# A change to a kernel

A Trainium2 kernel in Tile. Each change is traced through the code before it is run; then its result is given, and at the end why.

## The reference

~~~python
import numpy as np
import jax
import jax.numpy as jnp
def _softmax(x, axis=-1):
    return jax.nn.softmax(x, axis=axis)
def _gelu(x):
    return jax.nn.gelu(x, approximate=True)
def _silu(x):
    return jax.nn.silu(x)
def _sigmoid(x):
    return jax.nn.sigmoid(x)
def _layernorm(x, axis=-1, eps=1e-05):
    m = jnp.mean(x, axis=axis, keepdims=True)
    v = jnp.var(x, axis=axis, keepdims=True)
    return (x - m) / jnp.sqrt(v + eps)
def _scatter_add(tgt, idx, src, axis=0):
    return tgt.at[idx].add(src)
def _segment_sum(src, seg, n):
    return jax.ops.segment_sum(src, seg, n)
kernel_name = 'mk_flamingo_gated_d1_seqx_r4_d4e787'
def setup_inputs(seed: int=0):
    np.random.seed(seed)
    _w = jnp.asarray
    def _rec_inputs():
        import jax
        import jax.numpy as jnp
        _rk = jax.random.key(seed)
        x = 7.22e-05 + 1 * jax.random.normal(jax.random.fold_in(_rk, 1), (4, 512, 512), jnp.float32)
        _lenS = 512 - jax.random.randint(jax.random.fold_in(_rk, 7), (4,), 0, max(1, 512 // 4) + 1, jnp.int32)
        _lenS2 = 64 - jax.random.randint(jax.random.fold_in(_rk, 8), (4,), 0, max(1, 64 // 4) + 1, jnp.int32)
        _ctx_512P = jax.random.normal(jax.random.fold_in(_rk, 11), (4, 16, 128), jnp.float32)
        _ctx_512c = jax.random.dirichlet(jax.random.fold_in(_rk, 511), 0.3 * jnp.ones((16,), jnp.float32), (4, 64))
        _ctx_512t = jnp.einsum('bsk,bkd->bsd', _ctx_512c, _ctx_512P)
        _ctx_512t = _ctx_512t * jax.lax.rsqrt(jnp.mean(jnp.square(_ctx_512t)) + 1e-12) * 0.953939
        ctx_512 = -0.000514642 + 1.00011 * (_ctx_512t + 0.3 * jax.random.normal(jax.random.fold_in(_rk, 611), (4, 64, 128), jnp.float32))
        _g = jax.random.normal(jax.random.fold_in(_rk, 9001), (2, 1), jnp.float32)
        _g = jnp.sign(_g) * jnp.maximum(jnp.abs(_g), 1.0) + (_g == 0) * 1.0
        g_xattn = _g[0]
        g_ffn = _g[1]
        return (x, ctx_512, g_xattn, g_ffn)
    x, ctx_512, g_xattn, g_ffn = _rec_inputs()
    def _L0_xattn_setup():
        import jax, jax.numpy as jnp
        import numpy as np
        B, S, H, NH, L = (2, 512, 512, 16, 128)
        HD = H // NH
        key = jax.random.key(seed)
        k1, k2, k3, k4, k5 = jax.random.split(key, 5)
        scale = 0.02
        return {'q': jax.random.normal(k1, (B, S, H), dtype=jnp.float32), 'latent_kv': jax.random.normal(k2, (B, S, L), dtype=jnp.float32), 'Wq': jax.random.normal(k3, (H, H), dtype=jnp.float32) * scale, 'Wkv_expand': jax.random.normal(k4, (2 * H, L), dtype=jnp.float32) * scale, 'Wout': jax.random.normal(k5, (H, H), dtype=jnp.float32) * scale}
    _L0_xattn_all = _L0_xattn_setup()
    _L0_xattn_in = {k: v for k, v in _L0_xattn_all.items() if k in ('Wq', 'Wkv_expand', 'Wout')}
    del _L0_xattn_all
    def _L0_ffn_setup():
        import jax, jax.numpy as jnp
        import numpy as np
        B, S, DIM = (2, 512, 512)
        INTER = 256
        E = 8
        K = 2
        N_SHARED = 1
        ROUTE_SCALE = 1.0
        key = jax.random.key(seed)
        ks = jax.random.split(key, 8)
        s_in = 1.0 / np.sqrt(DIM)
        s_hid = 1.0 / np.sqrt(INTER)
        return {'x': jax.random.normal(ks[0], (B, S, DIM), dtype=jnp.float32), 'gate_w': jax.random.normal(ks[1], (E, DIM), dtype=jnp.float32) * s_in, 'w1': jax.random.normal(ks[2], (E, INTER, DIM), dtype=jnp.float32) * s_in, 'w2': jax.random.normal(ks[3], (E, DIM, INTER), dtype=jnp.float32) * s_hid, 'w3': jax.random.normal(ks[4], (E, INTER, DIM), dtype=jnp.float32) * s_in, 'ws1': jax.random.normal(ks[5], (N_SHARED * INTER, DIM), dtype=jnp.float32) * s_in, 'ws2': jax.random.normal(ks[6], (DIM, N_SHARED * INTER), dtype=jnp.float32) * s_hid, 'ws3': jax.random.normal(ks[7], (N_SHARED * INTER, DIM), dtype=jnp.float32) * s_in}
    _L0_ffn_all = _L0_ffn_setup()
    _L0_ffn_in = {k: v for k, v in _L0_ffn_all.items() if k in ('gate_w', 'w1', 'w2', 'w3', 'ws1', 'ws2', 'ws3')}
    del _L0_ffn_all
    return {'x': x, 'ctx_512': ctx_512, 'g_xattn': g_xattn, 'g_ffn': g_ffn, 'L0_xattn_Wq': _L0_xattn_in['Wq'], 'L0_xattn_Wkv_expand': _L0_xattn_in['Wkv_expand'], 'L0_xattn_Wout': _L0_xattn_in['Wout'], 'L0_ffn_gate_w': _L0_ffn_in['gate_w'], 'L0_ffn_w1': _L0_ffn_in['w1'], 'L0_ffn_w2': _L0_ffn_in['w2'], 'L0_ffn_w3': _L0_ffn_in['w3'], 'L0_ffn_ws1': _L0_ffn_in['ws1'], 'L0_ffn_ws2': _L0_ffn_in['ws2'], 'L0_ffn_ws3': _L0_ffn_in['ws3']}
def reference(x, ctx_512, g_xattn, g_ffn, L0_xattn_Wq, L0_xattn_Wkv_expand, L0_xattn_Wout, L0_ffn_gate_w, L0_ffn_w1, L0_ffn_w2, L0_ffn_w3, L0_ffn_ws1, L0_ffn_ws2, L0_ffn_ws3):
    import jax
    import jax.numpy as jnp
    def _L0_xattn_ref(q, latent_kv, Wq, Wkv_expand, Wout):
        import jax, jax.numpy as jnp
        import numpy as np
        B, S, H, NH, L = (2, 512, 512, 16, 128)
        HD = H // NH
        b, sq, _ = q.shape
        sk = latent_kv.shape[1]
        qp = q @ Wq.T
        kv = latent_kv @ Wkv_expand.T
        k, v = jnp.split(kv, 2, axis=-1)
        qh = qp.reshape(b, sq, NH, HD).transpose(0, 2, 1, 3)
        kh = k.reshape(b, sk, NH, HD).transpose(0, 2, 1, 3)
        vh = v.reshape(b, sk, NH, HD).transpose(0, 2, 1, 3)
        inv_sqrt_d = 1.0 / jnp.sqrt(jnp.float32(HD))
        scores = jnp.einsum('bhqd,bhkd->bhqk', qh, kh) * inv_sqrt_d
        causal = jnp.tril(jnp.ones((sq, sk), dtype=bool))
        scores = jnp.where(causal, scores, jnp.finfo(scores.dtype).min)
        attn = jax.nn.softmax(scores, axis=-1)
        out = jnp.einsum('bhqk,bhkd->bhqd', attn, vh)
        out = out.transpose(0, 2, 1, 3).reshape(b, sq, H)
        return out @ Wout.T
    def _L0_ffn_ref(x, gate_w, w1, w2, w3, ws1, ws2, ws3):
        import jax, jax.numpy as jnp
        import numpy as np
        B, S, DIM = (2, 512, 512)
        INTER = 256
        E = 8
        K = 2
        N_SHARED = 1
        ROUTE_SCALE = 1.0
        shape = x.shape
        xf = x.reshape(-1, DIM)
        scores = jax.nn.softmax(xf @ gate_w.T, axis=-1)
        weights, idx = jax.lax.top_k(scores, K)
        weights = weights * ROUTE_SCALE
        h = jnp.einsum('td,eid->eti', xf, w1)
        g = jax.nn.silu(h) * jnp.einsum('td,eid->eti', xf, w3)
        eo = jnp.einsum('eti,edi->etd', g, w2)
        comb = jnp.einsum('tke,tk->te', jax.nn.one_hot(idx, E, dtype=xf.dtype), weights)
        y = jnp.einsum('etd,te->td', eo, comb)
        z = jax.nn.silu(xf @ ws1.T) * (xf @ ws3.T) @ ws2.T
        return (y + z).reshape(shape)
    x = x + jnp.tanh(g_xattn[0]) * _L0_xattn_ref(_layernorm(x, axis=-1), ctx_512, L0_xattn_Wq, L0_xattn_Wkv_expand, L0_xattn_Wout)
    x = x + jnp.tanh(g_ffn[0]) * _L0_ffn_ref(_layernorm(x, axis=-1), L0_ffn_gate_w, L0_ffn_w1, L0_ffn_w2, L0_ffn_w3, L0_ffn_ws1, L0_ffn_ws2, L0_ffn_ws3)
    return x
_drawn_inputs = setup_inputs
def setup_inputs(seed=0):
    import zlib
    import numpy as np
    out = dict(_drawn_inputs(seed))
    spreads = {}
    factors = {'L0_xattn_Wq': 8.0}
    for name, (base, spread) in spreads.items():
        noise = np.random.default_rng([zlib.crc32(name.encode()), seed]).standard_normal(out[name].shape)
        drawn = base * np.exp(spread * noise) if base else spread * noise
        out[name] = jnp.asarray(drawn.astype(out[name].dtype))
    for name, factor in factors.items():
        out[name] = (out[name] * factor).astype(out[name].dtype)
    return out
~~~

## The kernel

This version passes the check below.

~~~python
import math
from contextlib import ExitStack
import concourse.bass as bass
import concourse.tile as tile
from concourse import mybir
from concourse.bass import ts
from concourse.masks import make_identity
from concourse._compat import with_exitstack
F32 = mybir.dt.float32
AF = mybir.ActivationFunctionType
ALU = mybir.AluOpType
AX = mybir.AxisListType
P = 128
B, S, D = 4, 512, 512
SK, L = 64, 128
NH, HD = 16, 32
NE, FF = 8, 256
DC = D // P
QT = S // P
NT = B * QT
FC = FF // P
HC = P // HD
NPAIR = NH // 2
EPS = 1e-5
NEG = -3.0e38
PSUM = bass.MemoryType.PSUM
@with_exitstack
def gated_cross_attention_moe(
    ctx: ExitStack,
    tc: tile.TileContext,
    x: bass.AP,
    ctx_t: bass.AP,
    g_xattn: bass.AP,
    g_ffn: bass.AP,
    wq: bass.AP,
    wkv: bass.AP,
    wo: bass.AP,
    gate_w: bass.AP,
    w13: bass.AP,
    w2: bass.AP,
    out: bass.AP,
):
    nc = tc.nc
    const = ctx.enter_context(tc.tile_pool(name="const", bufs=1))
    small = ctx.enter_context(tc.tile_pool(name="small", bufs=2))
    wpool = ctx.enter_context(tc.tile_pool(name="wpool", bufs=2))
    ps_big = ctx.enter_context(tc.tile_pool(name="ps_big", bufs=2, space=PSUM))
    ps_mm = ctx.enter_context(tc.tile_pool(name="ps_mm", bufs=4, space=PSUM))
    xs = [const.tile([P, QT, D], F32, name=f"x{b}") for b in range(B)]
    x2t = [const.tile([P, DC, S], F32, name=f"x2t{b}") for b in range(B)]
    comb = [const.tile([P, QT, NE], F32, name=f"comb{b}") for b in range(B)]
    rstd1 = [const.tile([P, QT, 1], F32, name=f"rstd1_{b}") for b in range(B)]
    mv1 = [const.tile([P, QT, 2], F32, name=f"mv1_{b}") for b in range(B)]
    gate_sb = const.tile([P, DC, NE], F32, name="gate_sb")
    tg_x = const.tile([P, 1], F32, name="tg_x")
    tg_f = const.tile([P, 1], F32, name="tg_f")
    ident = const.tile([P, P], F32, name="ident")
    make_identity(nc, ident)
    mask = const.tile([P, 1, SK], F32, name="mask")
    nc.gpsimd.memset(mask, 0.0)
    nc.gpsimd.affine_select(
        out=mask[:, 0, :], in_=mask[:, 0, :], compare_op=ALU.is_ge, fill=NEG,
        base=0, pattern=[[-1, SK]], channel_multiplier=1,
    )
    rank_i = const.tile([P, NE], mybir.dt.int32, name="rank_i")
    nc.gpsimd.iota(rank_i, pattern=[[-1, NE]], base=NE, channel_multiplier=0)
    rank = const.tile([P, 1, NE], F32, name="rank")
    nc.vector.tensor_copy(rank[:, 0, :], rank_i)
    def load_expert(e):
        w13_sb = wpool.tile([P, 2, DC, FF], F32, tag="w13", name=f"w13_{e}")
        w2_sb = wpool.tile([P, FC, D], F32, tag="w2", name=f"w2_{e}")
        nc.sync.dma_start(out=w13_sb, in_=w13[e])
        nc.sync.dma_start(out=w2_sb, in_=w2[e])
        return w13_sb, w2_sb
    def layernorm_stats(b, mv, rstd):
        st = small.tile([P, QT, 6], F32, tag="st", name="st")
        for t in range(QT):
            nc.vector.bn_stats(st[:, t, :], xs[b][:, t, :])
            nc.vector.bn_aggr(mv[:, t, :], st[:, t, :])
        ve = small.tile([P, QT, 1], F32, tag="ve", name="ve")
        nc.vector.tensor_scalar(ve, mv[:, :, 1:2], EPS, None, ALU.add)
        sd = small.tile([P, QT, 1], F32, tag="sd", name="sd")
        nc.scalar.activation(sd, ve, AF.Sqrt)
        r = small.tile([P, QT, 1], F32, tag="r", name="r")
        nc.vector.reciprocal(r, sd)
        c = small.tile([P, QT, 1], F32, tag="c", name="c")
        nc.vector.tensor_tensor(c, r, r, ALU.mult)
        nc.vector.tensor_tensor(c, c, ve, ALU.mult)
        nc.vector.tensor_scalar(c, c, -0.5, 1.5, ALU.mult, ALU.add)
        nc.vector.tensor_tensor(rstd, r, c, ALU.mult)
    def normalize_transpose(pool, b, t, mv, rstd, dst):
        xn = pool.tile([P, D], F32, tag="xn", name="xn")
        nc.vector.tensor_scalar(
            xn, xs[b][:, t, :], mv[:, t, 0:1], rstd[:, t, :], ALU.subtract, ALU.mult
        )
        pt = ps_mm.tile([P, DC, P], F32, tag="mm", name="pt")
        for c in range(DC):
            nc.tensor.transpose(pt[:, c, :], xn[:, ts(c, P)], ident)
        nc.scalar.copy(dst[:, :, ts(t, P)], pt)
    with ExitStack() as attn:
        aw = attn.enter_context(tc.tile_pool(name="aw", bufs=1))
        ab = attn.enter_context(tc.tile_pool(name="ab", bufs=1))
        a2 = attn.enter_context(tc.tile_pool(name="a2", bufs=2))
        a3 = attn.enter_context(tc.tile_pool(name="a3", bufs=3))
        wq_sb = aw.tile([P, DC, D], F32, name="wq_sb")
        wkv_sb = aw.tile([L, 2 * D], F32, name="wkv_sb")
        wo_sb = aw.tile([P, DC, D], F32, name="wo_sb")
        ctx_sb = aw.tile([L, B, 2, SK], F32, name="ctx_sb")
        for t in range(QT):
            nc.sync.dma_start(out=xs[0][:, t, :], in_=x[ts(t, P), :])
        nc.sync.dma_start(out=wq_sb, in_=wq)
        for r in range(2):
            nc.scalar.dma_start(out=ctx_sb[:, :, r, :], in_=ctx_t)
        nc.scalar.dma_start(out=wkv_sb, in_=wkv)
        nc.scalar.dma_start(out=tg_x, in_=g_xattn.partition_broadcast(P))
        nc.scalar.dma_start(out=tg_f, in_=g_ffn.partition_broadcast(P))
        for b in range(1, B):
            nc.sync.dma_start(
                out=xs[b], in_=x[ts(b, S), :].rearrange("(t p) d -> p t d", p=P)
            )
        nc.sync.dma_start(out=wo_sb, in_=wo)
        nc.sync.dma_start(out=gate_sb, in_=gate_w)
        weights = {e: load_expert(e) for e in range(2)}
        kbd = [aw.tile([P, DC, HC, SK], F32, name=f"kbd{i}") for i in range(2)]
        vbd = [aw.tile([P, DC, 2, P], F32, name=f"vbd{i}") for i in range(2)]
        for i in range(2):
            nc.gpsimd.memset(kbd[i], 0.0)
            nc.gpsimd.memset(vbd[i], 0.0)
        def project_q(xt, qt, chunks):
            for c in chunks:
                pq = ps_mm.tile([P, S], F32, tag="mm", name="pq")
                for k in range(DC):
                    nc.tensor.matmul(
                        pq, wq_sb[:, k, ts(c, P)], xt[:, k, :],
                        start=(k == 0), stop=(k == DC - 1),
                    )
                nc.scalar.copy(qt[:, c, :], pq)
        def project_kv(b):
            kb, vb = kbd[b % 2], vbd[b % 2]
            pk = ps_mm.tile([P, DC, SK], F32, tag="mm", name="pk")
            for c in range(DC):
                nc.tensor.matmul(
                    pk[:, c, :], wkv_sb[:, ts(c, P)], ctx_sb[:, b, 0, :], start=True, stop=True
                )
            for h in range(HC):
                r = slice(h * HD, (h + 1) * HD)
                nc.vector.tensor_copy(kb[r, :, h, :], pk[r, :, :])
            pv = ps_mm.tile([P, DC, 2, 2, HD], F32, tag="mm", name="pv")
            nc.tensor.matmul(
                pv.rearrange("p c i j d -> p (c i j d)"),
                ctx_sb[:, b, :, :].rearrange("p r k -> p (r k)"),
                wkv_sb[:, D : 2 * D], start=True, stop=True,
            )
            for i in range(2):
                for j in range(2):
                    r = slice(j * SK, (j + 1) * SK)
                    col = (2 * i + j) * HD
                    nc.vector.tensor_copy(vb[r, :, i, col : col + HD], pv[r, :, i, j, :])
        def scores(b, t, qt):
            psc = ps_big.tile([P, NH, SK], F32, tag="big", name="psc")
            for c in range(DC):
                nc.tensor.matmul(
                    psc[:, ts(c, HC), :], qt[:, c, ts(t, P)],
                    kbd[b % 2][:, c, :, :], start=True, stop=True,
                )
            pr = a3.tile([P, NH, SK], F32, tag="pr", name="pr")
            src = psc
            if t == 0:
                nc.vector.tensor_tensor(pr, psc, mask.broadcast_to([P, NH, SK]), ALU.add)
                src = pr
            mx = small.tile([P, NH, 1], F32, tag="mx", name="mx")
            nc.vector.tensor_reduce(mx, src, AX.X, ALU.max)
            nc.vector.tensor_tensor(pr, src, mx.broadcast_to([P, NH, SK]), ALU.subtract)
            nc.scalar.activation(pr, pr, AF.Exp, scale=1.0 / math.sqrt(HD))
            return pr
        def probabilities(pr):
            sm = small.tile([P, NH, 1], F32, tag="sm", name="sm")
            nc.vector.tensor_reduce(sm, pr, AX.X, ALU.add)
            rs = small.tile([P, NH, 1], F32, tag="rs", name="rs")
            nc.vector.reciprocal(rs, sm)
            nc.vector.tensor_tensor(pr, pr, rs.broadcast_to([P, NH, SK]), ALU.mult)
        def transpose_p(pr, prt, t):
            flat = pr.rearrange("p h k -> p (h k)")
            for half in range(2):
                pp = ps_mm.tile([P, NPAIR // 2, P], F32, tag="mm", name="pp")
                for i in range(NPAIR // 2):
                    nc.tensor.transpose(
                        pp[:, i, :], flat[:, ts(half * (NPAIR // 2) + i, P)], ident
                    )
                nc.scalar.copy(prt[:, ts(half, NPAIR // 2), ts(t, P)], pp)
        def attend(b, prt):
            at = ab.tile([P, DC, S], F32, tag="at", name="at")
            for c in range(DC):
                po = ps_mm.tile([P, S], F32, tag="mm", name="po")
                for i in range(2):
                    nc.tensor.matmul(
                        po, vbd[b % 2][:, c, i, :], prt[:, 2 * c + i, :],
                        start=(i == 0), stop=(i == 1),
                    )
                nc.scalar.copy(at[:, c, :], po)
            for t in range(QT):
                pd = ps_mm.tile([P, D], F32, tag="mm", name="pd")
                for c in range(DC):
                    nc.tensor.matmul(
                        pd, at[:, c, ts(t, P)], wo_sb[:, c, :],
                        start=(c == 0), stop=(c == DC - 1),
                    )
                nc.vector.scalar_tensor_tensor(
                    xs[b][:, t, :], pd, tg_x, xs[b][:, t, :], ALU.mult, ALU.add
                )
        def route(b):
            pl = ps_mm.tile([P, QT, NE], F32, tag="mm", name="pl")
            for t in range(QT):
                for k in range(DC):
                    nc.tensor.matmul(
                        pl[:, t, :], x2t[b][:, k, ts(t, P)], gate_sb[:, k, :],
                        start=(k == 0), stop=(k == DC - 1),
                    )
            full = [P, QT, NE]
            def wide(name):
                return small.tile(full, F32, tag=name, name=name)
            def row(src, op, name):
                r = small.tile([P, QT, 1], F32, tag=name, name=name)
                nc.vector.tensor_reduce(r, src, AX.X, op)
                return r
            def first_largest(v, n):
                m = row(v, ALU.max, f"m{n}")
                hit = wide(f"hit{n}")
                nc.vector.tensor_tensor(hit, v, m.broadcast_to(full), ALU.is_equal)
                nc.vector.tensor_tensor(hit, hit, rank.broadcast_to(full), ALU.mult)
                first = row(hit, ALU.max, f"first{n}")
                nc.vector.tensor_tensor(hit, hit, first.broadcast_to(full), ALU.is_equal)
                return m, hit
            lg = wide("lg")
            nc.vector.tensor_copy(lg, pl)
            m1, hot = first_largest(lg, 0)
            rest = wide("rest")
            nc.vector.scalar_tensor_tensor(rest, hot, NEG, lg, ALU.mult, ALU.add)
            _, hot2 = first_largest(rest, 1)
            nc.vector.tensor_tensor(hot, hot, hot2, ALU.add)
            nc.vector.tensor_tensor(lg, lg, m1.broadcast_to(full), ALU.subtract)
            ex = wide("ex")
            nc.scalar.activation(ex, lg, AF.Exp)
            den = row(ex, ALU.add, "den")
            inv = small.tile([P, QT, 1], F32, tag="inv", name="inv")
            nc.vector.reciprocal(inv, den)
            nc.vector.tensor_tensor(ex, ex, inv.broadcast_to(full), ALU.mult)
            nc.vector.scalar_tensor_tensor(comb[b], ex, tg_f, hot, ALU.mult, ALU.mult)
        def new_xt():
            return ab.tile([P, DC, S], F32, tag="xt", name="xt")
        def new_qt():
            return a2.tile([P, DC, S], F32, tag="qt", name="qt")
        def second_norm(b, mv, rstd):
            for t in range(QT):
                normalize_transpose(a3, b, t, mv, rstd, x2t[b])
        layernorm_stats(0, mv1[0], rstd1[0])
        xt = new_xt()
        for t in range(QT):
            normalize_transpose(a3, 0, t, mv1[0], rstd1[0], xt)
        for b in range(1, B):
            layernorm_stats(b, mv1[b], rstd1[b])
        nc.scalar.activation(tg_x, tg_x, AF.Tanh)
        nc.scalar.activation(tg_f, tg_f, AF.Tanh)
        project_kv(0)
        qt = new_qt()
        project_q(xt, qt, range(DC))
        normed = None
        for b in range(B):
            more = b + 1 < B
            prt = ab.tile([P, NPAIR, S], F32, tag="prt", name="prt")
            p0 = scores(b, 0, qt)
            p1 = scores(b, 1, qt)
            if normed:
                second_norm(*normed)
            probabilities(p0)
            if more:
                xt = new_xt()
                for t in range(QT):
                    normalize_transpose(a3, b + 1, t, mv1[b + 1], rstd1[b + 1], xt)
            transpose_p(p0, prt, 0)
            p2 = scores(b, 2, qt)
            probabilities(p1)
            if more:
                qt_next = new_qt()
                project_q(xt, qt_next, range(0, 2))
            transpose_p(p1, prt, 1)
            p3 = scores(b, 3, qt)
            probabilities(p2)
            if more:
                project_q(xt, qt_next, range(2, DC))
            transpose_p(p2, prt, 2)
            probabilities(p3)
            if normed:
                route(normed[0])
            if more:
                project_kv(b + 1)
                qt = qt_next
            transpose_p(p3, prt, 3)
            attend(b, prt)
            mv2 = small.tile([P, QT, 2], F32, tag="mv2", name="mv2")
            rstd2 = small.tile([P, QT, 1], F32, tag="rstd2", name="rstd2")
            layernorm_stats(b, mv2, rstd2)
            normed = (b, mv2, rstd2)
        second_norm(*normed)
        route(normed[0])
    gp = ctx.enter_context(tc.tile_pool(name="gp", bufs=2))
    def hidden(e, b):
        w13_sb = weights[e][0]
        ph = [ps_big.tile([P, FC, S], F32, tag="big", name=f"ph{w}") for w in range(2)]
        for w in range(2):
            for f in range(FC):
                for k in range(DC):
                    nc.tensor.matmul(
                        ph[w][:, f, :], w13_sb[:, w, k, ts(f, P)], x2t[b][:, k, :],
                        start=(k == 0), stop=(k == DC - 1),
                    )
        sl = gp.tile([P, FC, S], F32, tag="sl", name="sl")
        nc.scalar.activation(sl, ph[0], AF.Silu)
        g = gp.tile([P, FC, S], F32, tag="g", name="g")
        nc.vector.tensor_tensor(g, sl, ph[1], ALU.mult)
        return g
    def down(e, b, g):
        w2_sb = weights[e][1]
        for t in range(QT):
            py = ps_mm.tile([P, D], F32, tag="mm", name="py")
            for f in range(FC):
                nc.tensor.matmul(
                    py, g[:, f, ts(t, P)], w2_sb[:, f, :], start=(f == 0), stop=(f == FC - 1)
                )
            scale = tg_f if e == 0 else comb[b][:, t, e - 1 : e]
            nc.vector.scalar_tensor_tensor(
                xs[b][:, t, :], py, scale, xs[b][:, t, :], ALU.mult, ALU.add
            )
            if e == NE:
                nc.sync.dma_start(out=out[ts(b * QT + t, P), :], in_=xs[b][:, t, :])
    pending = None
    for e in range(1 + NE):
        for b in range(B):
            g = hidden(e, b)
            if pending:
                down(*pending)
                if b == 0 and e + 1 <= NE:
                    weights[e + 1] = load_expert(e + 1)
            pending = (e, b, g)
    down(*pending)
def _laid_out(inputs):
    import numpy as np
    a = {name: np.asarray(v) for name, v in inputs.items()}
    def chunked(w):
        w = np.swapaxes(w, -1, -2)
        w = w.reshape(*w.shape[:-2], w.shape[-2] // P, P, w.shape[-1])
        return np.swapaxes(w, -3, -2)
    def experts(shared, routed):
        return chunked(np.concatenate([shared[None], routed], axis=0))
    w1 = experts(a["L0_ffn_ws1"], a["L0_ffn_w1"])
    w3 = experts(a["L0_ffn_ws3"], a["L0_ffn_w3"])
    return {
        "x": a["x"].reshape(B * S, D),
        "ctx_t": a["ctx_512"].transpose(2, 0, 1),
        "g_xattn": a["g_xattn"],
        "g_ffn": a["g_ffn"],
        "wq": chunked(a["L0_xattn_Wq"]),
        "wkv": a["L0_xattn_Wkv_expand"].T,
        "wo": chunked(a["L0_xattn_Wout"]),
        "gate_w": chunked(a["L0_ffn_gate_w"]),
        "w13": np.stack([w1, w3], axis=2),
        "w2": experts(a["L0_ffn_ws2"], a["L0_ffn_w2"]),
    }
def kernel(**inputs):
    import numpy as np
    import concourse.bacc as bacc
    from concourse.bass_utils import run_bass_kernel_spmd
    nc = bacc.Bacc("TRN2", target_bir_lowering=False, num_devices=1)
    arrays, args = {}, []
    for name, a in _laid_out(inputs).items():
        a = np.ascontiguousarray(a)
        arrays[f"in_{name}_dram"] = a
        args.append(
            nc.dram_tensor(
                f"in_{name}_dram", a.shape, mybir.dt.from_np(a.dtype), kind="ExternalInput"
            ).ap()
        )
    args.append(nc.dram_tensor("out_dram", (B * S, D), F32, kind="ExternalOutput").ap())
    with tile.TileContext(nc) as tc:
        gated_cross_attention_moe(tc, *args)
    r = run_bass_kernel_spmd(nc, [arrays], core_ids=[0])
    return r.results[0]["out_dram"].reshape(B, S, D)
~~~

## The check

Each version is built for the chip and then run in the instruction-level simulator with its race detector on. The run must end, and the outputs must be finite and agree with the reference within bounds. A version can fail by a data race, a semaphore race, a deadlock, NaN or inf, wrong values, a read of memory that it has not written, or a refusal by the build. The simulator fills memory that was never written with NaN and refuses most reads of bytes that still belong to an earlier tile. Tile gives a tile its slot at its first write; tiles of one tag take their slots in the order in which the code first writes them, while other ready work may be reordered; a deadlock over slots is found when the kernel is built.

## Change 1, to the kernel above

~~~diff
--- before.py
+++ after.py
@@ -1,12 +1,15 @@
 import math
 from contextlib import ExitStack
+import numpy as np
 import concourse.bass as bass
 import concourse.tile as tile
 from concourse import mybir
-from concourse.bass import ts
+from concourse.bass import IndirectOffsetOnAxis, ds, ts
+from concourse.bass_types import dram_disjoint_views
 from concourse.masks import make_identity
 from concourse._compat import with_exitstack
 F32 = mybir.dt.float32
+I32 = mybir.dt.int32
 AF = mybir.ActivationFunctionType
 ALU = mybir.AluOpType
 AX = mybir.AxisListType
@@ -21,6 +24,10 @@
 FC = FF // P
 HC = P // HD
 NPAIR = NH // 2
+TOPK = 2
+CAP = B * S
+MAXT = (TOPK * B * S + NE * (P - 1)) // P
+ROWS = NE * CAP + (MAXT - TOPK * B * S // P) * P
 EPS = 1e-5
 NEG = -3.0e38
 PSUM = bass.MemoryType.PSUM
@@ -43,35 +50,52 @@
     nc = tc.nc
     const = ctx.enter_context(tc.tile_pool(name="const", bufs=1))
     small = ctx.enter_context(tc.tile_pool(name="small", bufs=2))
-    wpool = ctx.enter_context(tc.tile_pool(name="wpool", bufs=2))
     ps_big = ctx.enter_context(tc.tile_pool(name="ps_big", bufs=2, space=PSUM))
     ps_mm = ctx.enter_context(tc.tile_pool(name="ps_mm", bufs=4, space=PSUM))
+    dram = ctx.enter_context(tc.tile_pool(name="dram", bufs=1, space=bass.MemoryType.DRAM))
     xs = [const.tile([P, QT, D], F32, name=f"x{b}") for b in range(B)]
-    x2t = [const.tile([P, DC, S], F32, name=f"x2t{b}") for b in range(B)]
-    comb = [const.tile([P, QT, NE], F32, name=f"comb{b}") for b in range(B)]
+    gs = [const.tile([P, FC, S], F32, name=f"gs{b}") for b in range(B)]
     rstd1 = [const.tile([P, QT, 1], F32, name=f"rstd1_{b}") for b in range(B)]
     mv1 = [const.tile([P, QT, 2], F32, name=f"mv1_{b}") for b in range(B)]
+    pos_f = const.tile([P, TOPK, NT, 1], F32, name="pos_f")
+    pos = [const.tile([P, QT, TOPK], I32, name=f"pos{b}") for b in range(B)]
+    back = const.tile([P, TOPK, NT], I32, name="back")
+    wt = [const.tile([P, B, QT, 1], F32, name=f"wt{k}") for k in range(TOPK)]
+    taken = [const.tile([P, NE], F32, name=f"taken{b}") for b in range(B + 1)]
     gate_sb = const.tile([P, DC, NE], F32, name="gate_sb")
     tg_x = const.tile([P, 1], F32, name="tg_x")
     tg_f = const.tile([P, 1], F32, name="tg_f")
+    xg_d = dram.tile([ROWS, D], F32, name="xg_d")
+    yg_d = dram.tile([MAXT * P, D], F32, name="yg_d")
+    xg_w = dram_disjoint_views(xg_d, TOPK * NT)
     ident = const.tile([P, P], F32, name="ident")
     make_identity(nc, ident)
+    ones = const.tile([P, P], F32, name="ones")
+    nc.gpsimd.memset(ones, 1.0)
+    before = const.tile([P, P], F32, name="before")
+    nc.gpsimd.affine_select(
+        out=before, in_=ones, compare_op=ALU.is_gt, fill=0.0,
+        base=0, pattern=[[1, P]], channel_multiplier=-1,
+    )
+    nc.gpsimd.memset(taken[0], 0.0)
     mask = const.tile([P, 1, SK], F32, name="mask")
     nc.gpsimd.memset(mask, 0.0)
     nc.gpsimd.affine_select(
         out=mask[:, 0, :], in_=mask[:, 0, :], compare_op=ALU.is_ge, fill=NEG,
         base=0, pattern=[[-1, SK]], channel_multiplier=1,
     )
-    rank_i = const.tile([P, NE], mybir.dt.int32, name="rank_i")
-    nc.gpsimd.iota(rank_i, pattern=[[-1, NE]], base=NE, channel_multiplier=0)
-    rank = const.tile([P, 1, NE], F32, name="rank")
-    nc.vector.tensor_copy(rank[:, 0, :], rank_i)
-    def load_expert(e):
-        w13_sb = wpool.tile([P, 2, DC, FF], F32, tag="w13", name=f"w13_{e}")
-        w2_sb = wpool.tile([P, FC, D], F32, tag="w2", name=f"w2_{e}")
-        nc.sync.dma_start(out=w13_sb, in_=w13[e])
-        nc.sync.dma_start(out=w2_sb, in_=w2[e])
-        return w13_sb, w2_sb
+    def counting(name, shape, pattern, base=0):
+        n = int(np.prod(shape))
+        i = const.tile([P, n], I32, name=f"{name}_i")
+        nc.gpsimd.iota(i, pattern=pattern, base=base, channel_multiplier=0)
+        f = const.tile([P, *shape], F32, name=name)
+        flat = f if len(shape) == 1 else f.rearrange("p a b -> p (a b)")
+        nc.vector.tensor_copy(flat, i)
+        return f
+    rank = counting("rank", [1, NE], [[-1, NE]], base=NE)
+    region = counting("region", [1, NE], [[CAP, NE]])
+    tile_start = counting("tile_start", [1, CAP // P], [[P, CAP // P]])
+    tile_no = counting("tile_no", [MAXT, 1], [[1, MAXT]])
     def layernorm_stats(b, mv, rstd):
         st = small.tile([P, QT, 6], F32, tag="st", name="st")
         for t in range(QT):
@@ -88,8 +112,7 @@
         nc.vector.tensor_tensor(c, c, ve, ALU.mult)
         nc.vector.tensor_scalar(c, c, -0.5, 1.5, ALU.mult, ALU.add)
         nc.vector.tensor_tensor(rstd, r, c, ALU.mult)
-    def normalize_transpose(pool, b, t, mv, rstd, dst):
-        xn = pool.tile([P, D], F32, tag="xn", name="xn")
+    def normalize_transpose(xn, b, t, mv, rstd, dst):
         nc.vector.tensor_scalar(
             xn, xs[b][:, t, :], mv[:, t, 0:1], rstd[:, t, :], ALU.subtract, ALU.mult
         )
@@ -97,11 +120,15 @@
         for c in range(DC):
             nc.tensor.transpose(pt[:, c, :], xn[:, ts(c, P)], ident)
         nc.scalar.copy(dst[:, :, ts(t, P)], pt)
+    turned = ctx.enter_context(ExitStack())
+    xp = turned.enter_context(tc.tile_pool(name="xp", bufs=1, side="right"))
+    x2t = [xp.tile([P, DC, S], F32, name=f"x2t{b}") for b in range(B)]
     with ExitStack() as attn:
         aw = attn.enter_context(tc.tile_pool(name="aw", bufs=1))
         ab = attn.enter_context(tc.tile_pool(name="ab", bufs=1))
         a2 = attn.enter_context(tc.tile_pool(name="a2", bufs=2))
         a3 = attn.enter_context(tc.tile_pool(name="a3", bufs=3))
+        a4 = attn.enter_context(tc.tile_pool(name="a4", bufs=4))
         wq_sb = aw.tile([P, DC, D], F32, name="wq_sb")
         wkv_sb = aw.tile([L, 2 * D], F32, name="wkv_sb")
         wo_sb = aw.tile([P, DC, D], F32, name="wo_sb")
@@ -120,11 +147,18 @@
             )
         nc.sync.dma_start(out=wo_sb, in_=wo)
         nc.sync.dma_start(out=gate_sb, in_=gate_w)
-        weights = {e: load_expert(e) for e in range(2)}
-        kbd = [aw.tile([P, DC, HC, SK], F32, name=f"kbd{i}") for i in range(2)]
+        zeros = aw.tile([P, 1, D], F32, name="zeros")
+        nc.gpsimd.memset(zeros, 0.0)
+        for lo in range(0, ROWS, CAP):
+            n = min(CAP, ROWS - lo) // P
+            nc.sync.dma_start(
+                out=xg_d[lo : lo + n * P, :].rearrange("(p n) d -> p n d", p=P),
+                in_=zeros.broadcast_to([P, n, D]),
+            )
+        kbd = aw.tile([P, DC, HC, SK], F32, name="kbd")
         vbd = [aw.tile([P, DC, 2, P], F32, name=f"vbd{i}") for i in range(2)]
+        nc.gpsimd.memset(kbd, 0.0)
         for i in range(2):
-            nc.gpsimd.memset(kbd[i], 0.0)
             nc.gpsimd.memset(vbd[i], 0.0)
         def project_q(xt, qt, chunks):
             for c in chunks:
@@ -136,7 +170,7 @@
                     )
                 nc.scalar.copy(qt[:, c, :], pq)
         def project_kv(b):
-            kb, vb = kbd[b % 2], vbd[b % 2]
+            kb, vb = kbd, vbd[b % 2]
             pk = ps_mm.tile([P, DC, SK], F32, tag="mm", name="pk")
             for c in range(DC):
                 nc.tensor.matmul(
@@ -161,7 +195,7 @@
             for c in range(DC):
                 nc.tensor.matmul(
                     psc[:, ts(c, HC), :], qt[:, c, ts(t, P)],
-                    kbd[b % 2][:, c, :, :], start=True, stop=True,
+                    kbd[:, c, :, :], start=True, stop=True,
                 )
             pr = a3.tile([P, NH, SK], F32, tag="pr", name="pr")
             src = psc
@@ -208,7 +242,7 @@
                 nc.vector.scalar_tensor_tensor(
                     xs[b][:, t, :], pd, tg_x, xs[b][:, t, :], ALU.mult, ALU.add
                 )
-        def route(b):
+        def route(b, xn):
             pl = ps_mm.tile([P, QT, NE], F32, tag="mm", name="pl")
             for t in range(QT):
                 for k in range(DC):
@@ -237,26 +271,63 @@
             rest = wide("rest")
             nc.vector.scalar_tensor_tensor(rest, hot, NEG, lg, ALU.mult, ALU.add)
             _, hot2 = first_largest(rest, 1)
-            nc.vector.tensor_tensor(hot, hot, hot2, ALU.add)
+            both = wide("both")
+            nc.vector.tensor_tensor(both, hot, hot2, ALU.add)
+            earlier = wide("earlier")
+            nc.vector.tensor_copy(earlier[:, 0, :], taken[b])
+            for t in range(QT):
+                nc.vector.tensor_tensor(
+                    earlier[:, t + 1, :] if t + 1 < QT else taken[b + 1],
+                    earlier[:, t, :], both[:, t, :], ALU.add,
+                )
+            pr = ps_mm.tile(full, F32, tag="mm", name="pr")
+            flat = "p t e -> p (t e)"
+            nc.tensor.matmul(
+                pr.rearrange(flat), before, both.rearrange(flat), start=True, stop=False
+            )
+            nc.tensor.matmul(
+                pr.rearrange(flat), ones, earlier.rearrange(flat), start=False, stop=True
+            )
+            place = wide("place")
+            nc.vector.tensor_tensor(place, pr, region.broadcast_to(full), ALU.add)
+            for k, h in enumerate((hot, hot2)):
+                at = wide(f"at{k}")
+                nc.vector.tensor_tensor(at, place, h, ALU.mult)
+                where = pos_f[:, k, ts(b, QT), :]
+                nc.vector.tensor_reduce(where, at, AX.X, ALU.add)
+                nc.vector.tensor_copy(pos[b][:, :, k : k + 1], where)
+            for t in range(QT):
+                for k in range(TOPK):
+                    nc.gpsimd.indirect_dma_start(
+                        out=xg_w[TOPK * (b * QT + t) + k],
+                        out_offset=IndirectOffsetOnAxis(ap=pos[b][:, t, k : k + 1], axis=0),
+                        in_=xn[t], in_offset=None,
+                    )
             nc.vector.tensor_tensor(lg, lg, m1.broadcast_to(full), ALU.subtract)
             ex = wide("ex")
             nc.scalar.activation(ex, lg, AF.Exp)
             den = row(ex, ALU.add, "den")
             inv = small.tile([P, QT, 1], F32, tag="inv", name="inv")
             nc.vector.reciprocal(inv, den)
-            nc.vector.tensor_tensor(ex, ex, inv.broadcast_to(full), ALU.mult)
-            nc.vector.scalar_tensor_tensor(comb[b], ex, tg_f, hot, ALU.mult, ALU.mult)
+            nc.vector.tensor_scalar(wt[0][:, b], inv, tg_f, None, ALU.mult)
+            nc.vector.tensor_tensor(ex, ex, hot2, ALU.mult)
+            nc.vector.tensor_tensor(wt[1][:, b], row(ex, ALU.add, "second"), wt[0][:, b], ALU.mult)
         def new_xt():
             return ab.tile([P, DC, S], F32, tag="xt", name="xt")
         def new_qt():
             return a2.tile([P, DC, S], F32, tag="qt", name="qt")
+        def first_norm(b, xt):
+            for t in range(QT):
+                xn = a3.tile([P, D], F32, tag="xn", name="xn")
+                normalize_transpose(xn, b, t, mv1[b], rstd1[b], xt)
         def second_norm(b, mv, rstd):
+            xn = [a4.tile([P, D], F32, tag="xn2", name="xn2") for t in range(QT)]
             for t in range(QT):
-                normalize_transpose(a3, b, t, mv, rstd, x2t[b])
+                normalize_transpose(xn[t], b, t, mv, rstd, x2t[b])
+            return xn
         layernorm_stats(0, mv1[0], rstd1[0])
         xt = new_xt()
-        for t in range(QT):
-            normalize_transpose(a3, 0, t, mv1[0], rstd1[0], xt)
+        first_norm(0, xt)
         for b in range(1, B):
             layernorm_stats(b, mv1[b], rstd1[b])
         nc.scalar.activation(tg_x, tg_x, AF.Tanh)
@@ -271,12 +342,11 @@
             p0 = scores(b, 0, qt)
             p1 = scores(b, 1, qt)
             if normed:
-                second_norm(*normed)
+                xn2 = second_norm(*normed)
             probabilities(p0)
             if more:
                 xt = new_xt()
-                for t in range(QT):
-                    normalize_transpose(a3, b + 1, t, mv1[b + 1], rstd1[b + 1], xt)
+                first_norm(b + 1, xt)
             transpose_p(p0, prt, 0)
             p2 = scores(b, 2, qt)
             probabilities(p1)
@@ -291,7 +361,7 @@
             transpose_p(p2, prt, 2)
             probabilities(p3)
             if normed:
-                route(normed[0])
+                route(normed[0], xn2)
             if more:
                 project_kv(b + 1)
                 qt = qt_next
@@ -301,48 +371,163 @@
             rstd2 = small.tile([P, QT, 1], F32, tag="rstd2", name="rstd2")
             layernorm_stats(b, mv2, rstd2)
             normed = (b, mv2, rstd2)
-        second_norm(*normed)
-        route(normed[0])
-    gp = ctx.enter_context(tc.tile_pool(name="gp", bufs=2))
-    def hidden(e, b):
-        w13_sb = weights[e][0]
+        xn2 = second_norm(*normed)
+        route(normed[0], xn2)
+    wres = ctx.enter_context(tc.tile_pool(name="wres", bufs=1, reuse_waits="tile"))
+    gp = ctx.enter_context(tc.tile_pool(name="gp", bufs=2, reuse_waits="tile"))
+    sh13 = wres.tile([P, 2, DC, FF], F32, name="sh13")
+    sh2 = wres.tile([P, FC, D], F32, name="sh2")
+    nc.sync.dma_start(out=sh13, in_=w13[0])
+    nc.sync.dma_start(out=sh2, in_=w2[0])
+    w13_all = wres.tile([P, NE, 2, DC, FF], F32, name="w13_all")
+    w2_all = wres.tile([P, NE, FC, D], F32, name="w2_all")
+    for e in range(NE):
+        nc.sync.dma_start(out=w13_all[:, e], in_=w13[1 + e])
+        nc.sync.dma_start(out=w2_all[:, e], in_=w2[1 + e])
+    pn = ps_mm.tile([P, 1, NE], F32, tag="mm", name="pn")
+    nc.tensor.matmul(pn[:, 0, :], ones, taken[B], start=True, stop=True)
+    n = small.tile([P, NE, 1], F32, tag="n", name="n")
+    nc.vector.tensor_copy(n[:, :, 0], pn[:, 0, :])
+    def table(shape, name):
+        return gp.tile([P, *shape], F32, tag=name, name=name, bufs=1)
+    def summed(src, shape, name):
+        r = table(shape, name)
+        nc.vector.tensor_reduce(r, src, AX.X, ALU.add)
+        return r
+    full = [P, NE, CAP // P]
+    starts = table(full[1:], "starts")
+    nc.vector.tensor_tensor(
+        starts, n.broadcast_to(full), tile_start.broadcast_to(full), ALU.is_gt
+    )
+    tiles = table([1, NE], "tiles")
+    nc.vector.tensor_reduce(tiles[:, 0, :], starts, AX.X, ALU.add)
+    ends = table([1, NE], "ends")
+    nc.vector.tensor_copy(ends, tiles)
+    for e in range(1, NE):
+        nc.vector.tensor_tensor(
+            ends[:, :, e : e + 1], ends[:, :, e - 1 : e], tiles[:, :, e : e + 1], ALU.add
+        )
+    full = [P, MAXT, NE]
+    over = table(full[1:], "over")
+    nc.vector.tensor_tensor(
+        over, ends.broadcast_to(full), tile_no.broadcast_to(full), ALU.is_le
+    )
+    expert = summed(over, [MAXT, 1], "expert")
+    nc.vector.tensor_tensor(over, over, tiles.broadcast_to(full), ALU.mult)
+    first = summed(over, [MAXT, 1], "first")
+    rows = table([MAXT, 1], "rows")
+    nc.vector.tensor_tensor(rows, tile_no, first, ALU.subtract)
+    nc.vector.tensor_scalar(rows, rows, float(P), None, ALU.mult)
+    nc.vector.scalar_tensor_tensor(rows, expert, float(CAP), rows, ALU.mult, ALU.add)
+    row_of = const.tile([P, MAXT], I32, name="row_of")
+    nc.vector.tensor_copy(row_of, rows[:, :, 0])
+    nc.vector.tensor_scalar(expert, expert, float(NE - 1), None, ALU.min)
+    expert_of = const.tile([P, MAXT], I32, name="expert_of")
+    nc.vector.tensor_copy(expert_of, expert[:, :, 0])
+    full = [P, TOPK * NT, NE - 1]
+    unused = table([1, NE - 1], "unused")
+    nc.vector.tensor_scalar(
+        unused, tiles[:, :, : NE - 1], -float(P), float(CAP), ALU.mult, ALU.add
+    )
+    behind = table(full[1:], "behind")
+    at = pos_f.rearrange("p k n o -> p (k n) o")
+    nc.vector.tensor_tensor(
+        behind, region[:, :, 1:].broadcast_to(full), at.broadcast_to(full), ALU.is_le
+    )
+    nc.vector.tensor_tensor(behind, behind, unused.broadcast_to(full), ALU.mult)
+    less = summed(behind, [TOPK * NT, 1], "less")
+    nc.vector.tensor_tensor(back.rearrange("p k n -> p (k n)"), at[:, :, 0], less[:, :, 0], ALU.subtract)
+    for b in range(B):
         ph = [ps_big.tile([P, FC, S], F32, tag="big", name=f"ph{w}") for w in range(2)]
         for w in range(2):
             for f in range(FC):
                 for k in range(DC):
                     nc.tensor.matmul(
-                        ph[w][:, f, :], w13_sb[:, w, k, ts(f, P)], x2t[b][:, k, :],
+                        ph[w][:, f, :], sh13[:, w, k, ts(f, P)], x2t[b][:, k, :],
                         start=(k == 0), stop=(k == DC - 1),
                     )
-        sl = gp.tile([P, FC, S], F32, tag="sl", name="sl")
-        nc.scalar.activation(sl, ph[0], AF.Silu)
-        g = gp.tile([P, FC, S], F32, tag="g", name="g")
-        nc.vector.tensor_tensor(g, sl, ph[1], ALU.mult)
-        return g
-    def down(e, b, g):
-        w2_sb = weights[e][1]
+        nc.scalar.activation(gs[b], ph[0], AF.Silu)
+        nc.vector.tensor_tensor(gs[b], gs[b], ph[1], ALU.mult)
+    turned.close()
+    mp = ctx.enter_context(tc.tile_pool(name="mp", bufs=3, side="right", reuse_waits="tile"))
+    row_max = ROWS - P
+    def fetch(j):
+        xg = mp.tile([P, D], F32, tag="xg", name="xg")
+        r = nc.sync.value_load(row_of[0:1, j : j + 1], min_val=0, max_val=row_max)
+        nc.sync.dma_start(out=xg, in_=xg_d[ds(r, P), :])
+        return xg
+    def turn(xg):
+        pt = ps_mm.tile([P, DC, P], F32, tag="mm", name="pt")
+        for c in range(DC):
+            nc.tensor.transpose(pt[:, c, :], xg[:, ts(c, P)], ident)
+        xgt = mp.tile([P, DC, P], F32, tag="xgt", name="xgt")
+        nc.scalar.copy(xgt, pt)
+        return xgt
+    def hidden(j, xgt):
+        e = nc.tensor.value_load(expert_of[0:1, j : j + 1], min_val=0, max_val=NE - 1)
+        ph = ps_big.tile([P, 2, FF], F32, tag="big", name="ph")
+        for k in range(DC):
+            nc.tensor.matmul(
+                ph, xgt[:, k, :], w13_all[:, ds(e, 1), :, k, :],
+                start=(k == 0), stop=(k == DC - 1),
+            )
+        sl = gp.tile([P, FF], F32, tag="sl", name="sl")
+        nc.scalar.activation(sl, ph[:, 0, :], AF.Silu)
+        g = gp.tile([P, FF], F32, tag="g", name="g")
+        nc.vector.tensor_tensor(g, sl, ph[:, 1, :], ALU.mult)
+        return e, g
+    def turn_g(g):
+        pg = ps_mm.tile([P, FC, P], F32, tag="mm", name="pg")
+        for f in range(FC):
+            nc.tensor.transpose(pg[:, f, :], g[:, ts(f, P)], ident)
+        gt = gp.tile([P, FC, P], F32, tag="gt", name="gt")
+        nc.scalar.copy(gt, pg)
+        return gt
+    def down(j, e, gt):
+        py = ps_mm.tile([P, D], F32, tag="mm", name="py")
+        for f in range(FC):
+            nc.tensor.matmul(
+                py, gt[:, f, :], w2_all[:, ds(e, 1), f, :], start=(f == 0), stop=(f == FC - 1)
+            )
+        y = mp.tile([P, D], F32, tag="y", name="y")
+        nc.vector.tensor_copy(y, py)
+        nc.sync.dma_start(out=yg_d[ts(j, P), :], in_=y)
+    xg = {}
+    for j in range(2):
+        xg[j] = fetch(j)
+    xgt = {0: turn(xg[0])}
+    last = None
+    for j in range(MAXT):
+        if j + 2 < MAXT:
+            xg[j + 2] = fetch(j + 2)
+        e, g = hidden(j, xgt.pop(j))
+        if last:
+            down(*last)
+        if j + 1 < MAXT:
+            xgt[j + 1] = turn(xg[j + 1])
+        last = (j, e, turn_g(g))
+    down(*last)
+    for b in range(B):
         for t in range(QT):
-            py = ps_mm.tile([P, D], F32, tag="mm", name="py")
+            i = b * QT + t
+            for k in range(TOPK):
+                yk = mp.tile([P, D], F32, tag=f"y{k}", name=f"y{k}")
+                nc.gpsimd.indirect_dma_start(
+                    out=yk, out_offset=None, in_=yg_d,
+                    in_offset=IndirectOffsetOnAxis(ap=back[:, k, i : i + 1], axis=0),
+                )
+                nc.vector.scalar_tensor_tensor(
+                    xs[b][:, t, :], yk, wt[k][:, b, t, :], xs[b][:, t, :], ALU.mult, ALU.add
+                )
+            pz = ps_mm.tile([P, D], F32, tag="mm", name="pz")
             for f in range(FC):
                 nc.tensor.matmul(
-                    py, g[:, f, ts(t, P)], w2_sb[:, f, :], start=(f == 0), stop=(f == FC - 1)
-                )
-            scale = tg_f if e == 0 else comb[b][:, t, e - 1 : e]
+                    pz, gs[b][:, f, ts(t, P)], sh2[:, f, :], start=(f == 0), stop=(f == FC - 1)
+                )
             nc.vector.scalar_tensor_tensor(
-                xs[b][:, t, :], py, scale, xs[b][:, t, :], ALU.mult, ALU.add
-            )
-            if e == NE:
-                nc.sync.dma_start(out=out[ts(b * QT + t, P), :], in_=xs[b][:, t, :])
-    pending = None
-    for e in range(1 + NE):
-        for b in range(B):
-            g = hidden(e, b)
-            if pending:
-                down(*pending)
-                if b == 0 and e + 1 <= NE:
-                    weights[e + 1] = load_expert(e + 1)
-            pending = (e, b, g)
-    down(*pending)
+                xs[b][:, t, :], pz, tg_f, xs[b][:, t, :], ALU.mult, ALU.add
+            )
+            nc.sync.dma_start(out=out[ts(i, P), :], in_=xs[b][:, t, :])
 def _laid_out(inputs):
     import numpy as np
     a = {name: np.asarray(v) for name, v in inputs.items()}
~~~

### Trace

1. The diff in order.
 - Constants: `MAXT` = (4096+1016)//128 = 39, `ROWS` = 16384 + 7·128 = 17280.
 - Pools and tiles: `wpool`, `comb` go; `gs`, `pos_f`, `pos`, `back`, `wt`, `taken`, DRAM `xg_d` and `yg_d`, `ones`, `before`, and the `counting` tables come.
 - `x2t` moves to right-side pool `xp`; `a4` holds `xn2`; `zeros` fills `xg_d`; `kbd` becomes single.
 - `route` adds counts, positions and scatters.
 - After attention: resident weights, tables, a shared expert into `gs`, a loop over 39 row tiles with register indices, then gathers and output.

2. Is there space? Bytes per partition, padded to 32.
 - `const`: `xs` 32768, `gs` 16384, the rest 3808 (ident/ones/before 1536, mask 256, `counting` tables 576, `row_of` and `expert_of` 320, small ones 1120), total 52960.
 - `small`: 2016 × 2 = 4032. `xp`: 32768.
 - Attention: `aw` 36864, `ab` 32768, `a2` 16384, `a3` 18432, `a4` 8192, sum 112640. Peak is 202400.
 - Later: `wres` 8192+4096+65536+32768 = 110592; `gp` 3360 + 6144 = 9504. With `xp` still open: 52960+4032+32768+110592+9504 = 209856.
 - The Trainium skill's SBUF page gives about 208 KiB usable, 212992 bytes. The margin is about 3,000. `mp` has five tags × 3 × 2048 = 30720, which fits where `xp`'s 32768 was. PSUM: two `big` slots of two banks and four `mm` of one, eight banks.

3. Single `kbd`: does batch b+1 overwrite keys still in use? `project_kv(b + 1)` is written after `p3 = scores(b, 3, qt)`, the last reader. Tile orders those copies after those matmuls. `vbd` still alternates and `attend(b, prt)` comes later, with `vbd[b % 2]`. The off-diagonal zeros of `kbd` are never written.

4. Is every `xg_d` row written before a read? The fill loop has lo = 0, 2048, …, 16384; n is 16 eight times, then 896/128 = 7, ending at 17280. All rows get zeros. The scatters use `xg_w`, views of the same tile made with `dram_disjoint_views`. Among themselves they need no order if rows are unique. Whether the views stay ordered after the fill and before `fetch` rests in a helper whose body is not printed; its name and the tile it takes suggest it relaxes only view against view.

5. Are rows unique? `before` keeps 1 where m − p > 0, so as lhsT it sums partitions below m. `earlier[:, 0]` is `taken[b]`; t = 0,1,2 write `earlier[:, 1..3]`, and t = 3 writes `taken[b + 1]`. All four rows exist before the matmul with `ones`. Position = region + tokens of earlier tiles + tokens of lower partitions. `hot` and `hot2` are disjoint because `rest` pushes the first choice to −3e38, and `both` leaves `hot` intact. Each expert takes at most 2048 rows, its region size. The fp32 counts are exact and convert to int32 exactly.

6. The group in `pr`: first matmul `start=True` over all 32 columns, second `start=False` on the same ones. One group in one bank, so the has_written bits are cleared once.

7. Can `xn2` deadlock or be reused early? Four slots, four tiles per batch. Batch 0's are written in trip b=1 and read by its scatters in `route(normed[0], xn2)`; trip b=2 writes them again after those DMAs. Nothing needed by the scatters waits on the next batch's tiles. The last pair follows the loop in the same order.

8. Tile tables. `starts` tests n > 128·i, giving ceil(n/128); totals lie between 32 and 39. For tile j, `expert` counts ends ≤ j, `first` sums those experts' tiles, row = expert·2048 + (j−first)·128. Trial: counts all 512, tiles 4 each, total 32. j=0 gives row 0; j=5 gives expert 1, row 2048+128; j=38 gives expert 8, row 16384+6·128 = 17152. That equals `row_max`, and 17152+128 = 17280. The clamp turns expert 8 into 7 after `row_of` is formed. Spare tiles read zeros, so their results are finite.

9. Does `back` match? Position in expert e loses the sum of 2048 − 128·tiles for lower experts: `region[1:] <= at` selects entries 1..e, multiplied by `unused[0..e−1]`. The result is 128·(tiles before) + place, below 39·128 = 4992. All 4992 rows of `yg_d` are written by `down`, including j=38 through the last call. The gathers read the whole `yg_d` tile, so they follow every store.

10. Weights: the top probability is exp(0)/den, so `wt[0]` = inv·tg; `wt[1]` = exp(second)·inv·tg. This equals the former `comb`. `hot2` is not altered before it is used.

11. Operands of the dynamic matmuls. `w13_all[:, ds(e, 1), :, k, :]` is [128,1,2,256], with steps 1024 and 1; `ph` is [128,2,256], 512 fp32, one bank. `w2_all[:, ds(e, 1), f, :]` is [128,1,512] against [128,512]. Element counts agree; only a unit dim differs. The Trainium skill does not say how the builder compares ranks, and the printed lines give no reason for refusal. The register-held e loaded by the tensor queue is used by the tensor queue; the previous e remains live one trip for `down(*last)`.

12. Rotation in the loop. At j=0 `xg[2]` is fetched into the third slot; at j=1, `xg[3]` takes the slot of `xg[0]`, already turned. `gt` of j−1 is read by `down` before `turn_g` of j. At j=38 neither fetch nor turn runs. `py`, `pg` and `pt` are drained in order from four `mm` slots.

13. Other new operands: `gs[b]` times `ph[1]` has one PSUM input. GpSimd touches only SBUF and DRAM. Zero fill has a repeating source, which the DMA page permits. `mp` reuses `x2t` bytes after `turned.close()`, whose readers are traced matmuls, so Tile waits on them. `wres` follows the closed attention pools likewise.

14. Weighing: indices, bounds, coverage and weights all hold, and space fits with about 3,000 bytes to spare. The riskiest new access is the scatter through `xg_w`, closed by the position formula `tensor_tensor(place, pr, region...)` and by the views coming from `xg_d` itself. Residual doubt lies in the unseen view helper and unit-dim operands. The forecast is a pass.

Verdict before the run: it passes the check (chance of passing: 82 in 100).

### Result

The version passed the check. It also gave the right result on a Trainium2 chip.

## Why change 1 passed

A near version produced NaN or inf:

~~~text
NonfiniteError: xg_d_97 has 3584 nan elements, 5.46875%
~~~

From that version to this one (the hunks that bear on the fault; 12 others are left out):

~~~diff
--- before.py
+++ after.py
@@ -65,7 +67,6 @@
     tg_f = const.tile([P, 1], F32, name="tg_f")
     xg_d = dram.tile([ROWS, D], F32, name="xg_d")
-    yg_d = dram.tile([ROWS, D], F32, name="yg_d")
+    yg_d = dram.tile([MAXT * P, D], F32, name="yg_d")
     xg_w = dram_disjoint_views(xg_d, TOPK * NT)
-    yg_w = dram_disjoint_views(yg_d, MAXT)
     ident = const.tile([P, P], F32, name="ident")
     make_identity(nc, ident)
@@ -147,8 +148,16 @@
         nc.sync.dma_start(out=wo_sb, in_=wo)
         nc.sync.dma_start(out=gate_sb, in_=gate_w)
-        kbd = [aw.tile([P, DC, HC, SK], F32, name=f"kbd{i}") for i in range(2)]
+        zeros = aw.tile([P, 1, D], F32, name="zeros")
+        nc.gpsimd.memset(zeros, 0.0)
+        for lo in range(0, ROWS, CAP):
+            n = min(CAP, ROWS - lo) // P
+            nc.sync.dma_start(
+                out=xg_d[lo : lo + n * P, :].rearrange("(p n) d -> p n d", p=P),
+                in_=zeros.broadcast_to([P, n, D]),
+            )
+        kbd = aw.tile([P, DC, HC, SK], F32, name="kbd")
         vbd = [aw.tile([P, DC, 2, P], F32, name=f"vbd{i}") for i in range(2)]
+        nc.gpsimd.memset(kbd, 0.0)
         for i in range(2):
-            nc.gpsimd.memset(kbd[i], 0.0)
             nc.gpsimd.memset(vbd[i], 0.0)
         def project_q(xt, qt, chunks):
@@ -468,13 +492,13 @@
         y = mp.tile([P, D], F32, tag="y", name="y")
         nc.vector.tensor_copy(y, py)
-        nc.sync.dma_start(out=yg_w[j][ds(r, P), :], in_=y)
-    xg, r = {}, {}
+        nc.sync.dma_start(out=yg_d[ts(j, P), :], in_=y)
+    xg = {}
     for j in range(2):
-        xg[j], r[j] = fetch(j)
+        xg[j] = fetch(j)
     xgt = {0: turn(xg[0])}
     last = None
     for j in range(MAXT):
         if j + 2 < MAXT:
-            xg[j + 2], r[j + 2] = fetch(j + 2)
+            xg[j + 2] = fetch(j + 2)
         e, g = hidden(j, xgt.pop(j))
         if last:
~~~

The change reads whole 128-row tiles of `xg_d`, but the scatters write only one row per token and choice. Where an expert's count is not a multiple of 128, its last tile has rows that no scatter reaches. Spare tiles have none written at all.

The fill loop keeps this right: `for lo in range(0, ROWS, CAP)` writes rows 0 to 17280, eight blocks of 2048 and one of 896, before the scatters.

The near version lacked that loop. Its message names `xg_d` with 3584 NaN elements, 5.46875%. That is 3584 / 65536, or 7 rows of 512 in a read of 128 × 512. Likely it is a `fetch` of a last tile with 121 tokens; the message does not name the instruction. The rule comes from the check: memory never written is NaN.

The second buffer had gaps in the near version too. The near version stored at `yg_w[j][ds(r, P), :]` into a `ROWS`-row tensor, leaving gaps in it. Now `yg_d[ts(j, P), :]` over 39 values of j writes all 4992 rows. Whether those gaps alone would have been refused is not run.

The trace in hindsight. Step 4 decided it: it ran the fill to 17280 and found every row written. Step 8 added that spare tiles read zeros, and step 9 that all 4992 rows of `yg_d` are stored. Recounted: 39 tiles, 17280 rows, peaks of 202400 and 209856 bytes, margin about 3,000, `mp` 30720, last start 17152. Step 4 rested on the unprinted body of `dram_disjoint_views`, and step 11 on how the builder takes the unit dimension of `ds(e, 1)`; the pass settles both for this kernel. Step 14 named the scatter as the riskiest access, while the near run broke at the rows that scatters leave out, which step 4 had already closed.

To carry over. When a change scatters rows into a DRAM buffer and reads it back in whole 128-row tiles, check who writes the padding rows of each partly filled tile and of each spare tile before the read.
